# A change to a kernel

A Trainium2 kernel in raw Bass. Each change is traced through the code before it is run; then its result is given, and at the end why.

## The inputs

The reference program's inputs, by name, type and shape:

~~~text
x: float32 [4, 512, 128]
ctx_1024: float32 [4, 77, 128]
itok_BxS_0_1023: int32 [4, 512]
itok_BxS2_0_2047: int32 [4, 77]
mask_Bx1xSxS2_if1: int32 [4, 1, 512, 77]
L0_xattn_W_out: float32 [128, 128]
L0_xattn_b_out: float32 [128]
L0_ffn_W1: float32 [8, 128, 512]
L0_ffn_b1: float32 [8, 512]
L0_ffn_W2: float32 [8, 512, 128]
L0_ffn_b2: float32 [8, 128]
L0_ffn_Wr: float32 [128, 8]
L0_ffn_br: float32 [8]
L1_xattn_W_q: float32 [128, 128]
L1_xattn_b_q: float32 [128]
L1_xattn_W_k: float32 [128, 128]
L1_xattn_b_k: float32 [128]
L1_xattn_W_v: float32 [128, 128]
L1_xattn_b_v: float32 [128]
L1_ffn_router_w: float32 [128, 8]
L1_ffn_router_b: float32 [8]
L1_ffn_sw1: float32 [128, 256]
L1_ffn_sb1: float32 [256]
L1_ffn_sw2: float32 [256, 128]
L1_ffn_sb2: float32 [128]
L1_ffn_rw1: float32 [8, 128, 256]
L1_ffn_rb1: float32 [8, 256]
L1_ffn_rw2: float32 [8, 256, 128]
L1_ffn_rb2: float32 [8, 128]
L2_xattn_q1_w: float32 [128, 128]
L2_xattn_q2_w: float32 [128, 128]
L2_xattn_kv1_w: float32 [256, 128]
L2_xattn_kv2_w: float32 [256, 128]
L2_xattn_proj_w: float32 [128, 128]
L2_xattn_proj_b: float32 [128]
L2_xattn_norm_w: float32 [128]
L2_xattn_lambda_1: float32 [1, 16, 1, 1]
L2_xattn_lambda_2: float32 [1, 16, 1, 1]
L2_ffn_Wg: float32 [128, 8]
L2_ffn_bg: float32 [8]
L2_ffn_W1: float32 [8, 128, 512]
L2_ffn_b1: float32 [8, 512]
L2_ffn_W2: float32 [8, 512, 128]
L2_ffn_b2: float32 [8, 128]
L3_xattn_Wqkv: float32 [384, 128]
L3_xattn_Wout: float32 [128, 128]
L3_xattn_b_out: float32 [128]
L3_xattn_Wgate: float32 [128, 128]
L3_xattn_b_gate: float32 [128]
L3_xattn_gamma: float32 [128]
L3_xattn_beta: float32 [128]
L3_ffn_rms_weight: float32 [128]
L3_ffn_gate_w: float32 [8, 128]
L3_ffn_w1: float32 [8, 448, 128]
L3_ffn_w2: float32 [8, 128, 448]
L3_ffn_w3: float32 [8, 448, 128]
~~~

## The kernel

This version passes the check below. Parts that the changes do not touch are left out, as marked.

~~~python
from contextlib import ExitStack
import numpy as np
import concourse.bass as bass
from concourse import mybir
F32 = mybir.dt.float32
F32R = mybir.dt.float32r
I32 = mybir.dt.int32
ALU = mybir.AluOpType
ACT = mybir.ActivationFunctionType
AX = mybir.AxisListType
P = 128
B, S, K, D = 4, 512, 77, 128
NT = B * S // P
TG = S // P
NG = NT // TG
H, HD = 16, D // 16
RG, HR = 4, 4
E = 8
LN_EPS = 1e-5
# ... lines 20 to 22 left out
NBLK = -(-H * K // P)
BLOCKS = []
# ... lines 25 to 28 left out
VW = HD + 1
NHM = 3 * (NBLK - 1) + BLOCKS[-1][1]
VB = 12
VB_COLUMNS = [min(VB, NHM - i) for i in range(0, NHM, VB)]
# ... lines 33 to 57 left out
def build(nc, x_in, par_in, mask_in, w_in, out):
    ctx = ExitStack()
    def sb(name, shape, dt=F32):
        return ctx.enter_context(nc.sbuf_tensor(name, shape, dt))
    def under(name, widths, skip=()):
        with ExitStack() as freed:
            tensors = []
            for i, n in enumerate(widths):
                if i < len(skip) and skip[i]:
                    freed.enter_context(nc.sbuf_tensor(f"{name}_skip{i}", [P, skip[i]], F32))
                tensors.append(freed.enter_context(nc.sbuf_tensor(f"{name}{i}", [P, n], F32R)))
            return tensors
    def plain_sem(name):
        return ctx.enter_context(nc.semaphore(name))
    roles = {}
    class Signal:
        def __init__(self, role, total):
            sm, base = roles.get(role) or (ctx.enter_context(nc.semaphore(role)), 0)
            self.sem, self.base, self.total = sm, base, total
            roles[role] = (sm, base + total)
        def at(self, n):
            return self.base + n
    def sem(name, total=1):
        return Signal(name, total)
    with ctx:
        X = sb("X", [P, NT, D])
        xn = sb("xn", [P, NT, D])
        x_low = under("x_low", [NT * P])[0]
        xnT = sb("xnT", [P, NT * P])
        x_up = under("x_up", [NT * P])[0]
        qa = sb("qa", [P, NT * P])
        qb = sb("qb", [P, NT * P])
        par = sb("par", [P, NPAR])
        score = sb("score", [P, 3, H, K])
        hT = sb("hT", [P, 2, 4, 512])
        gact = score[:, 0, :, :].rearrange("p h k -> p (h k)")[:, 0:1024].rearrange("p (a n) -> p a n", a=2)
        w_halves_3, x_up_3 = under("gated", [8 * 4 * 112, NT * P], skip=[0, 4 * H * K - 8 * 4 * 112])
        regA = sb("regA", [P, 8192])
        w_halves = under("w_halves", [4 * 512], skip=[4096 + 4 * H * K])[0]
        regB = sb("regB", [P, 11264])
        kb_of = {f"L{i}x": reg[:, at:at + 4 * H * K].rearrange("p (s b h k) -> p s b h k", s=2, b=2, h=H)
                 for i, reg, at in ((0, regB, 4096), (2, regB, 4096), (3, regA, 0))}
        vaug = sb("vaug", [K, B, H + 1, VW])
        vblk = sb("vblk", [P, B, NHM * VW])
# ... lines 102 to 108 stand in the diff
        rstd = sb("rstd", [P, NT])
        vare = sb("vare", [P, NT])
        mhalf = sb("mhalf", [P, NT])
        mx = sb("mx", [P, 3, H])
        rec = sb("rec", [P, 2, H])
        lam = sb("lam", [P, H])
        oc = sb("oc", [P, 2, D])
        oc2 = sb("oc2", [P, 2, D])
        oss = sb("oss", [P, 2])
        osr = sb("osr", [P, 2])
        ocT = sb("ocT", [P, 2, P])
        attT = sb("attT", [P, 2, P])
        fin = sb("fin", [P, 5, D])
        gin = sb("gin", [P, 2, D])
        gdiff = sb("gdiff", [P, 2, D])
# ... lines 124 to 126 left out
        rs = sb("rs", [P, 6, 2 * NT])
        wts = sb("wts", [P, NT, 9])
        ctxn = score[0:K, 0, :, :].rearrange("p h k -> p (h k)")[:, 0:B * D].rearrange("p (b d) -> p b d", b=B)
        PS = ctx.enter_context(nc.psum_tensor("PS", [P, 8, 512], F32))
        def pc(name, rows=P):
            at, n = COLUMN[name]
            return par[0:rows, at:at + n]
        ident = pc("ident")
# ... lines 135 to 141 left out
        v_step = plain_sem("vector_step")
        p_step = plain_sem("pool_step")
# ... lines 144 to 148 left out
            def one(self):
                self.n += 1
                return 1
# ... lines 152 to 172 left out
        def sync_program(sp, last_x_done, x_dones):
# ... lines 174 to 191 left out
                        sp.dma_start(w3[:, e0:e1, :], w_in[f][2][:, e0:e1, :]).then_inc(w_loaded[f][i], 16)
                    sp.dma_start(w2[0:rows, e0:e1, :, :], w_in[f][1][:, e0:e1, :, :]).then_inc(w_loaded[f][i], 16)
            for g in range(NG):
# ... lines 195 to 249 stand in the diff
                for b in range(B):
                    nc.vector.bn_aggr(mv[0:K, b, :], stats[0:K, b, :]).then_inc(v_step, st.one())
                v.wait_ge(v_step, st.n)
                nc.vector.tensor_copy(rs[0:K, 0, 0:B], mv[0:K, 0:B, 1]).then_inc(s_var.sem, 1)
                v.wait_ge(s_rstd.sem, s_rstd.at(1))
                for b in range(B):
                    nc.vector.tensor_scalar(ctxn[:, b, :], pc("ctx", K)[:, b * D:b * D + D], mv[0:K, b, 0:1],
# ... lines 257 to 327 stand in the diff
            rstd_ready = sem("rstd", levels * NG)
            xn_ready = sem("xn", NT)
# ... lines 330 to 333 left out
            def vector(v, st):
                def statistics(level, g):
                    for t in range(TG * g, TG * g + TG):
                        if level == 0:
                            x_ready(v, t)
                            src = X[:, t, :]
                        else:
                            src = xn[:, t, :]
                        if level and second == "rms":
                            nc.vector.scalar_tensor_tensor(fin[:, t % 4, :], src, 1.0, src, ALU.mult, ALU.mult,
                                                                 accum_out=mv[:, t, 1:2]).then_inc(v_step, st.one())
                        else:
                            nc.vector.bn_stats(stats[:, t, :], src).then_inc(v_step, st.one())
                    v.wait_ge(v_step, st.n)
                    if level and second == "rms":
                        nc.vector.tensor_scalar(vare[:, TG * g:TG * g + TG], mv[:, TG * g:TG * g + TG, 1], 1.0 / D,
                                                RMS_EPS, ALU.mult, ALU.add).then_inc(var_ready.sem, 1)
# ... lines 351 to 356 left out
                def apply(level, g):
                    v.wait_ge(rstd_ready.sem, rstd_ready.at(NG * level + g + 1))
                    for t in range(TG * g, TG * g + TG):
                        src = X[:, t, :] if level == 0 else xn[:, t, :]
                        dst = xn[:, t, :] if level == 0 else qa[:, t * D:t * D + D]
# ... lines 362 to 383 left out
            def tensor(pe, route=None):
                for g in range(NG):
                    pe.wait_ge(xn_ready.sem, xn_ready.at(TG * (g + 1)))
                    if g >= 2:
                        read = upper_ready or xT_ready
                        pe.wait_ge(read.sem, read.at(g - 1))
                    for j in range(TG):
                        t = TG * g + j
                        src = xn[:, t, :] if levels == 1 else qa[:, t * D:t * D + D]
                        last = nc.tensor.transpose(PS[:, 4 + g % 2, j * P:j * P + P], src, ident)
                    last.then_inc(xT_psum.sem, 1)
                    if route and g:
                        route(pe, g - 1)
                if route:
                    route(pe, NG - 1)
# ... lines 399 to 415 left out
            def tensor(pe):
                for g in range(NG):
                    pe.wait_ge(xT_ready.sem, xT_ready.at(g + 1))
                    for s in range(n):
                        i = n * g + s
                        if i >= 2:
                            pe.wait_ge(q_used.sem, q_used.at(i - 1))
                        nc.tensor.matmul(PS[:, 6 + i % 2, :], pc(ws[s]), xnT[:, g * 512:g * 512 + 512],
                                         start=True, stop=True).then_inc(q_psum.sem, 1)
# ... lines 425 to 436 left out
            def vector(v, st):
                for g in range(NG):
                    c = slice(g * 512, g * 512 + 512)
                    v.wait_ge(q_psum.sem, q_psum.at(2 * g + 1))
                    nc.vector.tensor_tensor(qa[:, c], PS[:, 6, :], pc("cos"), ALU.mult).then_inc(q_used.sem, 1)
                    v.wait_ge(q_psum.sem, q_psum.at(2 * g + 2))
                    nc.vector.tensor_tensor(qb[:, c], PS[:, 7, :], pc("sin"), ALU.mult).then_inc(q_used.sem, 1)
                    v.wait_ge(q_used.sem, q_used.at(2 * g + 2))
                    nc.vector.tensor_tensor(qa[:, c], qa[:, c], qb[:, c], ALU.add).then_inc(q_ready.sem, 1)
            return dict(tensor=tensor, vector=vector, ready=q_ready, per=1, used=q_used, projections=n)
        def attention_stage(tag, q_ready, q_per, kv):
# ... lines 448 to 483 left out
            def tensor(pe):
                def scores(u):
# ... lines 486 to 491 left out
                    for r in range(RG):
                        last = nc.tensor.matmul(PS[:, r, 0:HR * K], q[s][:, t * P:t * P + P],
                                                kb[:, s, b % 2, HR * r:HR * r + HR, :], start=True, stop=True)
                    last.then_inc(scores_ready.sem, 1)
                def transposes(u):
                    pe.wait_ge(exp_ready.sem, exp_ready.at(u + 1))
                    for i, blocks in enumerate(groups):
# ... lines 499 to 501 left out
                        for j in blocks:
                            w = BLOCKS[j][2]
                            last = nc.tensor.transpose(PS[0:w, 4 + n % 2, (j % 4) * P:(j % 4) * P + P],
                                                       exps_of(u)[:, j * P:j * P + w], ident)
                        last.then_inc(pT_psum.sem, 1)
                def weighted(u):
# ... lines 508 to 510 left out
                    for j, (h0, nh, w) in enumerate(BLOCKS):
# ... lines 512 to 516 left out
                        else:
                            last = nc.tensor.matmul(PS[:, 6, h0 * VW:(h0 + nh) * VW], pT,
                                                    vblk[0:w, b, 3 * j * VW:(3 * j + nh) * VW],
                                                    start=False, stop=j == NBLK - 1)
                    last.then_inc(o_psum.sem, 1)
                def out_transpose(t):
                    pe.wait_ge(o_ready.sem, o_ready.at(t + 1))
                    if t:
                        free = g_in if tag == "L3x" else x_done
                        pe.wait_ge(free.sem, free.at(t))
                    nc.tensor.transpose(PS[:, 7, 0:P], (oc2 if tag == "L2x" else oc)[:, t % 2, :], ident)\
                        .then_inc(oT_psum.sem, 1)
                def out_project(t):
                    pe.wait_ge(oT_ready.sem, oT_ready.at(t + 1))
                    last = nc.tensor.matmul(PS[:, 7, P:2 * P], ocT[:, t % 2, :], pc(f"{tag}_wo"), start=True, stop=True)
                    if tag == "L3x":
                        last = nc.tensor.matmul(PS[:, 7, 2 * P:3 * P], pc("L3x_wo"), ocT[:, t % 2, :],
                                                start=True, stop=True)
                    last.then_inc(y_psum.sem, 1)
                def gate(t):
# ... lines 537 to 543 stand in the diff
                    if u + 2 < units:
                        scores(u + 2)
                    done = after_unit(u)
# ... lines 547 to 554 left out
                    if done is not None and tag == "L3x":
                        gate(done)
            def vector(v, st):
                def maxima(u):
# ... lines 559 to 561 left out
                    dst = score[:, u % 3, :, :]
                    dst4 = dst.rearrange("p (r h) k -> p r h k", r=RG)
                    m = mx[:, u % 3, :]
                    if tag == "L2x":
                        nc.vector.tensor_reduce(m, ps, AX.X, ALU.max).then_inc(v_step, st.one())
                        v.wait_ge(v_step, st.n)
                        nc.vector.tensor_tensor(dst4, ps, m.rearrange("p (r h) -> p r h", r=RG).unsqueeze(3)
                                                .to_broadcast([P, RG, HR, K]), ALU.subtract).then_inc(scores_used.sem, 1)
# ... lines 570 to 577 left out
                    nc.vector.tensor_reduce(m, dst, AX.X, ALU.max).then_inc(to_shift.sem, 1)
                def normalise(u):
# ... lines 580 to 585 left out
                    if tag == "L2x" and s:
                        nc.vector.tensor_tensor(r, r, lam[:, :], ALU.mult).then_inc(v_step, st.one())
# ... lines 588 to 667 left out
            def scalar(a, st):
                def exps(u):
                    ready = scores_used if sets == 2 else shifted
                    a.wait_ge(ready.sem, ready.at(u + 1))
# ... lines 672 to 674 left out
                for u in range(units + sets + (tag == "L3x")):
                    if tag == "L3x" and u >= 2:
                        t = u - 2
                        a.wait_ge(g_in.sem, g_in.at(t + 1))
                        nc.scalar.activation(gin[:, t % 2, :], gin[:, t % 2, :], ACT.Exp, scale=-1.0).then_inc(g_exp.sem, 1)
                    if u < units:
                        for i, blocks in enumerate(groups):
                            n, width = 3 * u + i, len(blocks) * P
# ... lines 683 to 685 left out
                            full = width if blocks[-1] < NBLK - 1 else width - P
                            nc.scalar.activation(hT[:, u % 2, i, 0:full], PS[:, 4 + n % 2, 0:full], ACT.Copy)\
                                .then_inc(*((pT_ready.sem, 1) if full == width else (a_step, st.one())))
                            if full < width:
                                rows = BLOCKS[-1][2]
                                nc.scalar.activation(hT[0:rows, u % 2, i, full:width], PS[0:rows, 4 + n % 2, full:width],
                                                     ACT.Copy).then_inc(pT_ready.sem, 1)
                    if u + 1 < units:
                        exps(u + 1)
            def pool(p, st):
                def spread_keys(b):
# ... lines 697 to 711 stand in the diff
                        if sets == 2 or t > 0:
                            spread_keys(t // TG + 1)
# ... lines 714 to 717 left out
                    if tag == "L2x":
                        p.wait_ge(ss_ready.sem, ss_ready.at(t + 1))
                        nc.gpsimd.tensor_scalar(oss[:, t % 2:t % 2 + 1], oss[:, t % 2:t % 2 + 1], 1.0 / D,
                                                RMS_EPS, ALU.mult, ALU.add).then_inc(p_step, st.one())
                        p.wait_ge(p_step, st.n)
                        nc.gpsimd.tensor_tensor(osr[:, t % 2:t % 2 + 1], oss[:, t % 2:t % 2 + 1], mhalf[:, 0:1],
                                                ALU.pow).then_inc(rms_ready.sem, 1)
            return dict(tensor=tensor, vector=vector, scalar=scalar, pool=pool, x_done=x_done)
        def single_stage(tag, q_ready, kv):
# ... lines 727 to 733 left out
            def tensor(pe):
                def scores(b):
                    pe.wait_ge(q_ready.sem, q_ready.at(b + 1))
                    if b >= 2:
                        pe.wait_ge(shifted.sem, shifted.at(b - 1))
                    for j in range(TG):
                        t = TG * b + j
# ... lines 741 to 746 stand in the diff
                        scores(b + 1)
                    pe.wait_ge(exp_ready.sem, exp_ready.at(b + 1))
                    for j in range(TG):
                        last = nc.tensor.transpose(PS[0:K, 2 + b % 2, j * P:j * P + P], score[:, b % 2, j, :], ident)
                    last.then_inc(pT_psum.sem, 1)
                    pe.wait_ge(pT_ready.sem, pT_ready.at(b + 1))
                    if b >= 2:
                        pe.wait_ge(x_done.sem, x_done.at(TG * (b - 1)))
                    for j in range(TG):
                        last = nc.tensor.matmul(PS[:, 4 + b % 2, j * P:j * P + P], hT[0:K, b % 2, 0, j * P:j * P + P],
                                                v1[:, b, :], start=True, stop=True)
                    last.then_inc(o_psum.sem, 1)
            def vector(v, st):
                def shift(b):
                    v.wait_ge(scores_ready.sem, scores_ready.at(b + 1))
                    ps = PS[:, b % 2, 0:TG * K].rearrange("p (j k) -> p j k", j=TG)
                    m = mx[:, b % 2, 0:TG]
                    nc.vector.tensor_reduce(m, ps, AX.X, ALU.max).then_inc(v_step, st.one())
                    v.wait_ge(v_step, st.n)
                    nc.vector.tensor_tensor(score[:, b % 2, 0:TG, :], ps, m.unsqueeze(2).to_broadcast([P, TG, K]),
                                            ALU.subtract).then_inc(shifted.sem, 1)
                shift(0)
                for b in range(B):
                    if b + 1 < B:
                        shift(b + 1)
                    v.wait_ge(exp_ready.sem, exp_ready.at(b + 1))
                    r = rec[:, b % 2, 0:TG]
                    nc.vector.tensor_reduce(r, score[:, b % 2, 0:TG, :], AX.X, ALU.add).then_inc(v_step, st.one())
                    v.wait_ge(v_step, st.n)
                    nc.vector.reciprocal(r, r).then_inc(v_step, st.one())
                    v.wait_ge(v_step, st.n)
                    v.wait_ge(o_psum.sem, o_psum.at(b + 1))
                    for j in range(TG):
                        t = TG * b + j
                        nc.vector.scalar_tensor_tensor(X[:, t, :], PS[:, 4 + b % 2, j * P:j * P + P], r[:, j:j + 1],
                                                       X[:, t, :], ALU.mult, ALU.add).then_inc(x_done.sem, 1)
            def scalar(a, st):
                def exps(b):
                    a.wait_ge(shifted.sem, shifted.at(b + 1))
                    nc.scalar.activation(score[:, b % 2, 0:TG, :], score[:, b % 2, 0:TG, :], ACT.Exp,
                                         scale=float(D) ** -0.5).then_inc(exp_ready.sem, 1)
# ... lines 788 to 794 left out
        def route_stage(tag, xT_ready):
# ... lines 796 to 807 left out
            def tensor(pe, g):
                pe.wait_ge(xT_ready.sem, xT_ready.at(g + 1))
                for t in range(TG * g, TG * g + TG):
                    last = nc.tensor.matmul(PS[:, 6, t * E:t * E + E], xnT[:, t * P:t * P + P], pc(f"{tag}_wr"),
                                            start=True, stop=True)
                    if t % TG == TG - 1:
                        last.then_inc(logits_psum.sem, 1)
# ... lines 815 to 819 left out
                        nc.tensor.matmul(PS[:, 7, i * P:i * P + P], pc("before"), oh, start=True, stop=True)
# ... lines 821 to 851 left out
            def vector(v, st, middle):
# ... lines 853 to 897 left out
                else:
# ... lines 899 to 928 left out
                    if tag == "L2f":
# ... lines 930 to 935 left out
                        side, step = 0, 1
                        while step < 2 * NT:
                            a, b = rc[:, side, :, :], rc[:, 1 - side, :, :]
                            nc.vector.tensor_copy(b[:, 0:step, :], a[:, 0:step, :]).then_inc(v_step, st.one())
                            nc.vector.tensor_tensor(b[:, step:, :], a[:, step:, :], a[:, 0:2 * NT - step, :], ALU.add).then_inc(v_step, st.one())
                            v.wait_ge(v_step, st.n)
                            side, step = 1 - side, 2 * step
# ... lines 943 to 946 left out
                        nc.vector.tensor_tensor(pos, work, oh12, ALU.mult).then_inc(v_step, st.one())
# ... lines 948 to 953 left out
                        nc.vector.tensor_tensor(work, oh12, both.unsqueeze(2).to_broadcast([P, 2 * NT, E]), ALU.mult).then_inc(v_step, st.one())
# ... lines 955 to 960 left out
                    if tag == "L1f":
                        nc.vector.memset(wts[:, :, E:E + 1], 1.0).then_inc(v_step, st.one())
                        nc.vector.tensor_tensor(wv, pr, eq, ALU.mult).then_inc(w_ready.sem, 1)
                    else:
                        nc.vector.tensor_tensor(w, pr, eq, ALU.mult).then_inc(v_step, st.one())
                        v.wait_ge(v_step, st.n)
                        nc.vector.tensor_tensor(wv, w, over_e(g12), ALU.mult).then_inc(w_ready.sem, 1)
# ... lines 968 to 974 left out
                        other = PS[:, 6 + g % 2, :].rearrange("p (t d) -> p t d", d=D)
                    nc.vector.tensor_tensor(xs, xs, other, ALU.add).then_inc(x_first.sem, 1)
# ... lines 977 to 983 stand in the diff
            w1, w3, w2 = views(tag)
            steps = n_e * NG
# ... lines 986 to 994 left out
            def tensor(pe):
                def hidden(n):
# ... lines 997 to 1003 left out
                    for k in range(chunks):
# ... lines 1005 to 1007 left out
                        for m in range(2 if gated else 1):
                            w_up, w_low = (halves[:, e % 2, m, u, k * rows:(k + 1) * rows] for u in range(2))
                            dst = PS[0:rows, 2 * m + i % banks, :]
                            nc.tensor.matmul(dst, w_up, upper[:, cols], start=True, stop=False)
                            nc.tensor.matmul(dst, w_up, x_low[:, cols], start=False, stop=False)
                            last = nc.tensor.matmul(dst, w_low, upper[:, cols], start=False, stop=True)
                        last.then_inc(h_psum.sem, 1)
                def output(n):
# ... lines 1016 to 1021 left out
                    for j in range(TG):
                        for k in range(chunks):
                            last = nc.tensor.matmul(PS[:, 4 + n % 2, j * P:j * P + P],
                                                    hT[0:rows, n % 2, k, j * P:j * P + P], w2[0:rows, e, k, :],
                                                    start=k == 0, stop=k == chunks - 1)
                    last.then_inc(y_psum.sem, 1)
                nm["tensor"](pe, ro["tensor"])
                hidden(0)
                ro["tensor_counts"](pe)
                for n in range(steps):
                    if n + 1 < steps:
                        hidden(n + 1)
# ... lines 1034 to 1039 stand in the diff
            def scalar(a, st):
                ro["scalar"](a, st)
                for i in range(steps * chunks):
# ... lines 1043 to 1048 stand in the diff
                            a.wait_ge(h_ready.sem, h_ready.at(i - 1))
                        nc.scalar.activation(gact[0:rows, i % 2, :], PS[0:rows, i % 2, :], c["act"]).then_inc(s_ready.sem, 1)
                    else:
# ... lines 1052 to 1054 left out
                        nc.scalar.activation(hT[:, n % 2, k, :], PS[:, i % 4, :], c["act"],
                                             bias=pc(f"{tag}_b1")[:, col:col + 1]).then_inc(h_ready.sem, 1)
            def vector(v, st):
                def gate(n):
                    for k in range(chunks):
                        i = n * chunks + k
                        v.wait_ge(s_ready.sem, s_ready.at(i + 1))
                        if k == 0 and n >= 2:
                            v.wait_ge(y_psum.sem, y_psum.at(n - 1))
                        nc.vector.tensor_tensor(hT[0:rows, n % 2, k, :], gact[0:rows, i % 2, :], PS[0:rows, 2 + i % 2, :],
                                                ALU.mult).then_inc(h_ready.sem, 1)
                ro["vector"](v, st, lambda: gate(0) if gated else None)
                v.wait_ge(ro["w_ready"].sem, ro["w_ready"].at(1))
                for n in range(steps):
                    e, g = n // NG, n % NG
                    if n == 2:
                        v.wait_ge(y_used.sem, y_used.at(2 * TG))
                        if not gated:
                            ro["vector_first"](v)
                        v.wait_ge(x_first.sem, x_first.at(NG))
                    if gated and n + 1 < steps:
                        gate(n + 1)
                    v.wait_ge(y_psum.sem, y_psum.at(n + 1))
                    for j in range(TG):
                        t = TG * g + j
                        if n >= NG:
                            v.wait_ge(y_used.sem, y_used.at(TG * (n - NG) + j + 1))
# ... lines 1082 to 1087 stand in the diff
                    p.wait_ge(h_psum.sem, h_psum.at(chunks * NG * (e - 1)))
                ws = [w1, w3] if gated else [w1]
                for m, w in enumerate(ws):
                    nc.gpsimd.tensor_copy(halves[:, e % 2, m, 0, :], w[:, e, :]).then_inc(p_step, st.one())
                p.wait_ge(p_step, st.n)
                for m, w in enumerate(ws):
                    ins = nc.gpsimd.tensor_tensor(halves[:, e % 2, m, 1, :], w[:, e, :],
                                                  halves[:, e % 2, m, 0, :].bitcast(F32), ALU.subtract)
                    ins.then_inc(*((w_split.sem, 1) if w is ws[-1] else (p_step, st.one())))
                p.wait_ge(p_step, st.n)
            def pool_early(p, st):
                split_weights(p, st, 0)
            def pool(p, st):
                for g in range(NG):
                    p.wait_ge(upper_ready.sem, upper_ready.at(g + 1))
                    p.wait_ge(logits_read.sem, logits_read.at(g + 1))
                    cols = slice(g * 512, g * 512 + 512)
                    nc.gpsimd.tensor_tensor(x_low[:, cols], xnT[:, cols], upper[:, cols].bitcast(F32), ALU.subtract)\
# ... lines 1106 to 1111 stand in the diff
            nc.vector.memset(vaug[:, :, :, HD:VW], 1.0).then_inc(v_step, st.one())
            nc.vector.memset(vaug[:, :, H:H + 1, 0:HD], 0.0).then_inc(v_step, st.one())
            nc.vector.memset(vfull[:, :, 3 * VW:], 0.0).then_inc(v_step, st.one())
            nc.vector.memset(mhalf[:, :], -0.5).then_inc(v_step, st.one())
            v.wait_ge(v_step, st.n)
            v.sem_inc(const_ready, 1)
            v.wait_ge(mask_loaded, 16)
            m = qb[:, 0:NT * K].bitcast(I32).rearrange("p (t k) -> p t k", t=NT)
            nc.vector.tensor_scalar(bound[:, :, :], m, 0, 3.0e38, ALU.not_equal, ALU.mult).then_inc(v_step, st.one())
# ... lines 1121 to 1125 left out
        stages.append(dict(vector=constants_vector, pool=constants_pool))
# ... lines 1127 to 1129 left out
        def tensor_start(pe):
            pe.wait_ge(par_in_1, 16)
        stages.append(dict(tensor=tensor_start))
        def after(sm, base=0):
# ... lines 1134 to 1136 left out
        def add(st):
            stages.append({k: st.get(k) for k in ("tensor", "vector", "scalar", "pool")})
            return st
        x_ready = loaded
# ... lines 1141 to 1159 stand in the diff
            x_ready = after(at["x_done"])
            tag = f"L{layer}f"
            if layer == 3:
# ... lines 1163 to 1169 stand in the diff
            x_ready = after(ff["x_done"], ff["base"])
        final = sem("x_final", NT)
        block = ctx.enter_context(nc.Block())
# ... lines 1173 to 1176 left out
        def _(pe):
            for s in stages:
                if s.get("tensor"):
                    s["tensor"](pe)
        @block.vector
        def _(v):
            st = Steps()
            for s in stages:
                if s.get("vector"):
                    s["vector"](v, st)
            for t in range(NT):
                x_ready(v, t)
                v.sem_inc(final.sem, 1)
# ... lines 1190 to 1202 left out
def bilinear(n_in, n_out):
    scale = n_out / n_in
    inv = 1.0 / scale
    kernel_scale = max(inv, 1.0)
    at = (np.arange(n_out, dtype=np.float64) + 0.5) * inv - 0.5
    x = np.abs(at[None, :] - np.arange(n_in, dtype=np.float64)[:, None]) / kernel_scale
    w = np.maximum(0.0, 1.0 - x)
    total = w.sum(axis=0, keepdims=True)
# ... lines 1211 to 1213 left out
def tables():
    pos = np.arange(128, dtype=np.float64)
    dist = np.abs(pos[None, :] - pos[:, None])
    bias = np.exp(-dist * 0.1) - dist * 0.05
# ... lines 1218 to 1223 left out
    cos = np.cos(ang)[:, d % half].T
    sin = np.sin(ang)[:, d % half].T * np.where(d < half, -1.0, 1.0)[:, None]
    heads = np.arange(P)[:, None] // HD == np.arange(H)[None, :]
    hmask = np.concatenate([(np.arange(P)[:, None] + j * P) // K == h0 + np.arange(min(3, NHM - 3 * j))[None, :]
                            for j, (h0, _, _) in enumerate(BLOCKS)], axis=1)
    wrap = np.arange(K + P)[None, :] % K == np.arange(K)[:, None]
    before = np.arange(P)[:, None] < np.arange(P)[None, :]
    return dict(ident=np.eye(P), heads=heads, headsc=heads * float(HD) ** -0.5, hmask=hmask, wrap=wrap, before=before, ones=np.ones((P, P)), cos=cos, sin=sin, tbias=tb,
                iota=np.tile(np.arange(E), (P, 1)))
# ... lines 1233 to 1244 left out
    ctx = a["ctx_1024"]
# ... lines 1246 to 1250 left out
        ctxT=ctx.transpose(2, 0, 1).reshape(D, B * K), ctx=ctx.transpose(1, 0, 2).reshape(K, B * D),
# ... lines 1252 to 1257 left out
        L2x_k2=kv2[:D].T, L2x_wo=a["L2_xattn_proj_w"].T, L2x_bo=row(a["L2_xattn_proj_b"]),
# ... lines 1259 to 1261 left out
        L3x_v=qkv[2 * D:].T, L3x_wo=a["L3_xattn_Wout"].T, L3x_bo=row(a["L3_xattn_b_out"]),
        L3x_boc=col(a["L3_xattn_b_out"]), L3x_wg=a["L3_xattn_Wgate"].T, L3x_bg=row(a["L3_xattn_b_gate"]),
        L3x_gamma=col(a["L3_xattn_gamma"]), L3x_beta=col(a["L3_xattn_beta"]),
# ... lines 1265 to 1267 left out
    for name, (at, n) in COLUMN.items():
# ... lines 1269 to 1288 left out
    for f, ws in w.items():
# ... lines 1290 to 1299 left out
~~~

## The check

Each version is built for the chip and then run in the instruction-level simulator with its race detector on. The run must end, and the outputs must be finite and agree with the reference within bounds. A version can fail by a data race, a semaphore race, a deadlock, NaN or inf, wrong values, a read of memory that it has not written, or a refusal by the build. The simulator fills memory that was never written with NaN and refuses most reads of bytes that still belong to an earlier tile. The race detector takes semaphore waits and drains, with what follows from them, as order. Queue order serves between TensorE's matmuls and transposes, except in the row-tile case below; on another engine it does not order a compute instruction's write after an earlier compute instruction's read, whatever the distance. It also counts as data races, when nothing orders them, two engines on one PSUM bank and 32-partition quadrant, reads included; two matmuls from different row tiles of one tiling mode into one bank and quadrant; and two Pool instructions in which different Q7 cores both read or both write the same 16 partitions, the cores being counted from each operand's start partition. A wait on an engine's compute instruction covers its earlier compute instructions. Most reads of SBUF or PSUM bytes last written under another tensor's name are refused, padding included.

## Change 1, to the kernel above

~~~diff
--- before.py
+++ after.py
@@ -102,7 +102,8 @@
         vfull = sb("vfull", [P, B, H * VW])
         k1T = sb("k1T", [P, B * K])
         k2T = sb("k2T", [P, B * K])
-        v1 = sb("v1", [K, B, D])
+        k3T = sb("k3T", [P, B * D])
+        v1 = k3T[0:K, :].rearrange("k (b d) -> k b d", b=B)
         bound = regB[:, 0:NT * K].rearrange("p (t k) -> p t k", t=NT)
         stats = sb("stats", [P, NT, 6])
         mv = sb("mv", [P, NT, 2])
@@ -195,55 +196,70 @@
                 sp.wait_ge(last_x_done.sem, last_x_done.at(TG * (g + 1)))
                 sp.dma_start(out[:, TG * g:TG * g + TG, :], X[:, TG * g:TG * g + TG, :]).then_inc(stored, 16)
             sp.wait_ge(stored, 16 * NG)
-        def kv_stages(tag):
+        def kv_stage(tag):
             multi = tag != "L1x"
-            psum_n = {"L0x": 0, "L1x": 2, "L2x": 3, "L3x": 4}[tag]
-            s_psum = sem("kv_psum", psum_n)
-            kT_ready = sem("kT_ready", 1)
-            v_ready = sem("v_ready", 1)
-            vb_psum = sem("vb_psum", len(VB_COLUMNS) if multi else 0)
-            vb_ready = sem("vb_ready", len(VB_COLUMNS) if multi else 0)
-            c_ready = sem("ctx_normalised", 1 if tag == "L3x" else 0)
-            cT_ready = sem("ctx_transposed", 1 if tag == "L3x" else 0)
-            s_var = sem("ctx_variance", 1 if tag == "L3x" else 0)
-            s_rstd = sem("ctx_rstd", 1 if tag == "L3x" else 0)
+            first_k, n_v, first_vb = {"L0x": (0, 0, 1), "L1x": (0, 1, 2), "L2x": (0, 2, 3), "L3x": (1, 3, 4)}[tag]
+            total = first_vb + (len(VB_COLUMNS) if multi else 0)
+            in_psum = total - (tag == "L0x")
+            kv_psum = sem("kv_psum", in_psum)
+            kv_read = sem("kv_read", total)
+            if tag == "L3x":
+                kT_ready = sem("keys_rotated")
+                c_ready = sem("ctx_normalised")
+                s_var = sem("ctx_variance")
+                s_rstd = sem("ctx_rstd")
             keysT = {"L0x": [pc("ctxT")], "L1x": [k1T[:, :]], "L2x": [k1T[:, :], k2T[:, :]], "L3x": [k2T[:, :]]}[tag]
-            def values(pe, bank, ctxT, w):
+            keysW = {"L0x": [], "L1x": ["L1x_wk"], "L2x": ["L2x_k1", "L2x_k2"], "L3x": ["L3x_k", "L3x_kr"]}[tag]
+            valuesW = {"L0x": None, "L1x": "L1x_wv", "L2x": "L2x_v1", "L3x": "L3x_v"}[tag]
+            ctxT = k1T[:, :] if tag == "L3x" else pc("ctxT")
+            def bank(i):
+                return (0 if tag == "L0x" else 6) + i % 2
+            def tensor_ctx(pe):
+                pe.wait_ge(c_ready.sem, c_ready.at(1))
                 for b in range(B):
-                    last = nc.tensor.matmul(PS[0:K, bank, b * D:b * D + D], ctxT[:, b * K:b * K + K], pc(w),
-                                            start=True, stop=True)
-                last.then_inc(s_psum.sem, 1)
-            def tensor_early(pe):
-                if tag == "L0x":
-                    return
+                    last = nc.tensor.transpose(PS[:, bank(0), b * K:b * K + K], ctxn[:, b, :], ident[0:K, 0:K])
+                last.then_inc(kv_psum.sem, 1)
+            def tensor_keys(pe):
                 if tag == "L1x":
                     pe.wait_ge(par_in_2, 16)
-                cT, ws = pc("ctxT"), {"L1x": ["L1x_wk"], "L2x": ["L2x_k1", "L2x_k2"], "L3x": ["L3x_k", "L3x_kr"]}[tag]
-                if tag == "L3x":
-                    pe.wait_ge(c_ready.sem, c_ready.at(1))
-                    for b in range(B):
-                        last = nc.tensor.transpose(PS[:, 3, b * K:b * K + K], ctxn[:, b, :], ident[0:K, 0:K])
-                    last.then_inc(s_psum.sem, 1)
-                    pe.wait_ge(cT_ready.sem, cT_ready.at(1))
-                    cT = k1T[:, :]
-                for i, w in enumerate(ws):
-                    nc.tensor.matmul(PS[:, i, 0:B * K], pc(w), cT, start=True, stop=True).then_inc(s_psum.sem, 1)
-                values(pe, 2, cT, {"L1x": "L1x_wv", "L2x": "L2x_v1", "L3x": "L3x_v"}[tag])
-            def scalar_early(a, st):
-                if tag == "L3x":
-                    a.wait_ge(s_psum.sem, s_psum.at(1))
-                    nc.scalar.activation(k1T[:, :], PS[:, 3, 0:B * K], ACT.Identity, scale=pc("L3x_gamma"),
-                                         bias=pc("L3x_beta")).then_inc(cT_ready.sem, 1)
-            def pool_early(p, st):
-                if tag == "L3x":
-                    p.wait_ge(s_var.sem, s_var.at(1))
-                    nc.gpsimd.tensor_scalar(rs[0:K, 2, 0:B], rs[0:K, 0, 0:B], LN_EPS, None, ALU.add).then_inc(p_step, st.one())
-                    p.wait_ge(p_step, st.n)
-                    nc.gpsimd.tensor_tensor(rs[0:K, 1, 0:B], rs[0:K, 2, 0:B], mhalf[0:K, 0:B], ALU.pow)\
-                        .then_inc(s_rstd.sem, 1)
-            def vector_early(v, st):
-                if tag != "L3x":
-                    return
+                if first_k:
+                    pe.wait_ge(kv_read.sem, kv_read.at(first_k))
+                for i, w in enumerate(keysW):
+                    nc.tensor.matmul(PS[:, bank(first_k + i), 0:B * K], pc(w), ctxT, start=True, stop=True)\
+                        .then_inc(kv_psum.sem, 1)
+            def tensor_values(pe):
+                if n_v >= 2:
+                    pe.wait_ge(kv_read.sem, kv_read.at(n_v - 1))
+                for b in range(B):
+                    last = nc.tensor.matmul(PS[0:K, bank(n_v), b * D:b * D + D], ctxT[:, b * K:b * K + K], pc(valuesW),
+                                            start=True, stop=True)
+                last.then_inc(kv_psum.sem, 1)
+            def tensor_blocks(pe, which):
+                pe.wait_ge(kv_read.sem, kv_read.at(n_v + 1))
+                for i in which:
+                    n = first_vb + i
+                    if n >= 2:
+                        pe.wait_ge(kv_read.sem, kv_read.at(n - 1))
+                    dst = PS[:, bank(n), 0:B * VB * VW].rearrange("p (b c) -> p b c", b=B)
+                    for j in range(4 * i, min(4 * i + 4, NBLK)):
+                        h0, at = BLOCKS[j][0], j * P % K
+                        w = min(3, NHM - 3 * j)
+                        last = nc.tensor.matmul(dst[:, :, 3 * (j % 4) * VW:(3 * (j % 4) + w) * VW],
+                                                pc("wrap", K)[:, at:at + P],
+                                                vaug[:, :, h0:h0 + w, :].rearrange("k b n w -> k b (n w)"),
+                                                start=True, stop=True)
+                    last.then_inc(kv_psum.sem, 1)
+            def scalar_ctx(a, st):
+                a.wait_ge(kv_psum.sem, kv_psum.at(1))
+                nc.scalar.activation(k1T[:, :], PS[:, bank(0), 0:B * K], ACT.Identity, scale=pc("L3x_gamma"),
+                                     bias=pc("L3x_beta")).then_inc(kv_read.sem, 1)
+            def pool_ctx(p, st):
+                p.wait_ge(s_var.sem, s_var.at(1))
+                nc.gpsimd.tensor_scalar(rs[0:K, 2, 0:B], rs[0:K, 0, 0:B], LN_EPS, None, ALU.add).then_inc(p_step, st.one())
+                p.wait_ge(p_step, st.n)
+                nc.gpsimd.tensor_tensor(rs[0:K, 1, 0:B], rs[0:K, 2, 0:B], mhalf[0:K, 0:B], ALU.pow)\
+                    .then_inc(s_rstd.sem, 1)
+            def vector_ctx(v, st):
                 for b in range(B):
                     nc.vector.bn_stats(stats[0:K, b, :], pc("ctx", K)[:, b * D:b * D + D]).then_inc(v_step, st.one())
                 v.wait_ge(v_step, st.n)
@@ -257,71 +273,75 @@
                                             rs[0:K, 1, b:b + 1], ALU.subtract, ALU.mult).then_inc(v_step, st.one())
                 v.wait_ge(v_step, st.n)
                 v.sem_inc(c_ready.sem, 1)
-            def vector(v, st):
-                if tag == "L1x":
-                    v.wait_ge(s_psum.sem, s_psum.at(1))
-                    nc.vector.tensor_scalar(k1T[:, :], PS[:, 0, 0:B * K], pc("L1x_bk"), None, ALU.add)\
-                        .then_inc(kT_ready.sem, 1)
-                    v.wait_ge(s_psum.sem, s_psum.at(2))
-                    nc.vector.tensor_tensor(v1[:, :, :], PS[0:K, 2, :].rearrange("k (b d) -> k b d", b=B),
-                                            pc("L1x_bv", K).unsqueeze(1).to_broadcast([K, B, D]), ALU.add)\
-                        .then_inc(v_ready.sem, 1)
-                    return
+            def vector_keys(v, st):
+                for i, w in enumerate(keysW):
+                    n = first_k + i
+                    src = PS[:, bank(n), 0:B * K]
+                    v.wait_ge(kv_psum.sem, kv_psum.at(n + 1))
+                    if tag == "L1x":
+                        nc.vector.tensor_scalar(k1T[:, :], src, pc("L1x_bk"), None, ALU.add).then_inc(kv_read.sem, 1)
+                    elif tag == "L2x":
+                        nc.vector.tensor_copy((k1T, k2T)[i][:, :], src).then_inc(kv_read.sem, 1)
+                    else:
+                        nc.vector.tensor_tensor((k2T, k3T)[i][:, 0:B * K].rearrange("p (b k) -> p b k", b=B),
+                                                src.rearrange("p (b k) -> p b k", b=B),
+                                                pc(("cos", "sin")[i])[:, 0:K].unsqueeze(1).to_broadcast([P, B, K]),
+                                                ALU.mult).then_inc(kv_read.sem, 1)
+                if tag == "L3x":
+                    v.wait_ge(kv_read.sem, kv_read.at(first_k + 2))
+                    nc.vector.tensor_tensor(k2T[:, :], k2T[:, :], k3T[:, 0:B * K], ALU.add).then_inc(kT_ready.sem, 1)
+            def vector_values(v, st):
                 if tag == "L0x":
                     v.wait_ge(par_in_1, 16)
-                    v.sem_inc(kT_ready.sem, 1)
-                if tag == "L2x":
-                    for i, dst in enumerate((k1T, k2T)):
-                        v.wait_ge(s_psum.sem, s_psum.at(i + 1))
-                        nc.vector.tensor_copy(dst[:, :], PS[:, i, 0:B * K]).then_inc(v_step, st.one())
-                    v.wait_ge(v_step, st.n)
-                    v.sem_inc(kT_ready.sem, 1)
-                if tag == "L3x":
-                    for i, (dst, tab) in enumerate(((k2T, "cos"), (k1T, "sin"))):
-                        v.wait_ge(s_psum.sem, s_psum.at(4))
-                        nc.vector.tensor_tensor(dst[:, :].rearrange("p (b k) -> p b k", b=B),
-                                                PS[:, i, 0:B * K].rearrange("p (b k) -> p b k", b=B),
-                                                pc(tab)[:, 0:K].unsqueeze(1).to_broadcast([P, B, K]), ALU.mult)\
-                            .then_inc(v_step, st.one())
-                    v.wait_ge(v_step, st.n)
-                    nc.vector.tensor_tensor(k2T[:, :], k2T[:, :], k1T[:, :], ALU.add).then_inc(kT_ready.sem, 1)
+                else:
+                    v.wait_ge(kv_psum.sem, kv_psum.at(n_v + 1))
+                if tag == "L1x":
+                    nc.vector.tensor_tensor(v1[:, :, :], PS[0:K, bank(n_v), :].rearrange("k (b d) -> k b d", b=B),
+                                            pc("L1x_bv", K).unsqueeze(1).to_broadcast([K, B, D]), ALU.add)\
+                        .then_inc(kv_read.sem, 1)
+                    return
                 for b in range(B):
-                    if tag == "L0x":
-                        src = pc("ctx", K)[:, b * D:b * D + D]
-                    else:
-                        v.wait_ge(s_psum.sem, s_psum.at(psum_n))
-                        src = PS[0:K, 2, b * D:b * D + D]
+                    src = (pc("ctx", K) if tag == "L0x" else PS[0:K, bank(n_v), :])[:, b * D:b * D + D]
                     nc.vector.tensor_copy(vaug[:, b, 0:H, 0:HD], src.rearrange("k (h d) -> k h d", h=H))\
                         .then_inc(v_step, st.one())
                 v.wait_ge(v_step, st.n)
-                v.sem_inc(v_ready.sem, 1)
-                for i, n in enumerate(VB_COLUMNS):
-                    v.wait_ge(vb_psum.sem, vb_psum.at(i + 1))
-                    by_block = PS[:, i, 0:B * VB * VW].rearrange("p (b n w) -> p b n w", b=B, w=VW)
-                    ms = pc("hmask")[:, VB * i:VB * i + n].unsqueeze(1).unsqueeze(3)
+                v.sem_inc(kv_read.sem, 1)
+            def vector_blocks(v, st, which):
+                for i in which:
+                    n, width = first_vb + i, VB_COLUMNS[i]
+                    v.wait_ge(kv_psum.sem, kv_psum.at(in_psum - total + n + 1))
+                    by_block = PS[:, bank(n), 0:B * VB * VW].rearrange("p (b n w) -> p b n w", b=B, w=VW)
+                    ms = pc("hmask")[:, VB * i:VB * i + width].unsqueeze(1).unsqueeze(3)
                     if i == 0:
                         nc.vector.tensor_tensor(vfull[:, :, 0:3 * VW].rearrange("p b (n w) -> p b n w", w=VW),
                                                 by_block[:, :, 0:3, :], ms[:, :, 0:3, :].to_broadcast([P, B, 3, VW]),
                                                 ALU.mult).then_inc(v_step, st.one())
-                    nc.vector.tensor_tensor(vblk[:, :, VB * i * VW:(VB * i + n) * VW].rearrange("p b (n w) -> p b n w", w=VW),
-                                            by_block[:, :, 0:n, :], ms.to_broadcast([P, B, n, VW]), ALU.mult)\
-                        .then_inc(vb_ready.sem, 1)
-                v.wait_ge(v_step, st.n)
-            def tensor(pe):
-                pe.wait_ge(v_ready.sem, v_ready.at(1))
-                if tag == "L1x":
-                    return
-                for j in range(NBLK):
-                    h0, at, i = BLOCKS[j][0], j * P % K, j // 4
-                    n = min(3, NHM - 3 * j)
-                    dst = PS[:, i, 0:B * VB * VW].rearrange("p (b c) -> p b c", b=B)
-                    last = nc.tensor.matmul(dst[:, :, 3 * (j % 4) * VW:(3 * (j % 4) + n) * VW],
-                                            pc("wrap", K)[:, at:at + P], vaug[:, :, h0:h0 + n, :].rearrange("k b n w -> k b (n w)"),
-                                            start=True, stop=True)
-                    if j % 4 == 3 or j == NBLK - 1:
-                        last.then_inc(vb_psum.sem, 1)
-            early = dict(tensor=tensor_early, vector=vector_early, scalar=scalar_early, pool=pool_early)
-            return early, dict(vector=vector, tensor=tensor), dict(keysT=keysT, kT_ready=kT_ready, vb_ready=vb_ready)
+                        v.wait_ge(v_step, st.n)
+                    dst = vblk[:, :, VB * i * VW:(VB * i + width) * VW].rearrange("p b (n w) -> p b n w", w=VW)
+                    nc.vector.tensor_tensor(dst, by_block[:, :, 0:width, :], ms.to_broadcast([P, B, width, VW]), ALU.mult)\
+                        .then_inc(kv_read.sem, 1)
+            parts = {}
+            def part(step, **engines):
+                for engine, f in engines.items():
+                    parts.setdefault(engine, {})[step] = f
+            if tag == "L3x":
+                part(6, vector=vector_ctx)
+                part(8, tensor=tensor_ctx)
+                part(10, scalar=scalar_ctx)
+            part(10, tensor=tensor_keys, vector=vector_keys)
+            part(12, tensor=tensor_values, vector=vector_values)
+            if multi:
+                part(14, tensor=lambda pe: tensor_blocks(pe, (0, 1)), vector=lambda v, st: vector_blocks(v, st, (0, 1)))
+                part(16, tensor=lambda pe: tensor_blocks(pe, (2,)), vector=lambda v, st: vector_blocks(v, st, (2,)))
+            def tensor_start(pe):
+                tensor_blocks(pe, (0, 1, 2))
+            def vector_start(v, st):
+                vector_values(v, st)
+                vector_blocks(v, st, (0, 1, 2))
+            keys_ready = {"L0x": (kv_read, 1), "L1x": (kv_read, 1), "L2x": (kv_read, 2)}.get(tag)
+            return dict(parts=parts, pool=pool_ctx if tag == "L3x" else None, tensor_start=tensor_start,
+                        vector_start=vector_start, keysT=keysT, kT_ready=keys_ready or (kT_ready, 1),
+                        all_read=(kv_read, total))
         def norm_stage(tag, x_ready, second=None, post=None):
             levels = 2 if second else 1
             var_ready = sem("var", levels * NG)
@@ -537,7 +557,8 @@
                     pe.wait_ge(aT_ready.sem, aT_ready.at(t + 1))
                     nc.tensor.matmul(PS[:, 7, 3 * P:4 * P], attT[:, t % 2, :], pc("L3x_wg"), start=True, stop=True)\
                         .then_inc(g_psum.sem, 1)
-                pe.wait_ge(kv["vb_ready"].sem, kv["vb_ready"].at(len(VB_COLUMNS)))
+                read, n_read = kv["all_read"]
+                pe.wait_ge(read.sem, read.at(n_read))
                 scores(0)
                 scores(1)
                 for u in range(units + sets):
@@ -697,15 +718,16 @@
                     for s in range(sets):
                         if b >= 2:
                             p.wait_ge(scores_ready.sem, scores_ready.at(sets * TG * (b - 1)))
-                        keys = kv["keysT"][s][:, b * K:b * K + K].unsqueeze(1).to_broadcast([P, H, K])
-                        nc.gpsimd.tensor_tensor(kb[:, s, b % 2, :, :], keys, spread.unsqueeze(2).to_broadcast([P, H, K]),
+                        keysT = kv["keysT"][s][:, b * K:b * K + K].unsqueeze(1).to_broadcast([P, H, K])
+                        nc.gpsimd.tensor_tensor(kb[:, s, b % 2, :, :], keysT, spread.unsqueeze(2).to_broadcast([P, H, K]),
                                                 ALU.mult).then_inc(kb_ready.sem, 1)
                 def shift(u):
                     p.wait_ge(to_shift.sem, to_shift.at(u + 1))
                     nc.gpsimd.tensor_tensor(score[:, u % 3, :, :], score[:, u % 3, :, :],
                                             mx[:, u % 3, :].unsqueeze(2).to_broadcast([P, H, K]), ALU.subtract)\
                         .then_inc(shifted.sem, 1)
-                p.wait_ge(kv["kT_ready"].sem, kv["kT_ready"].at(1))
+                keys, n_keys = kv["kT_ready"]
+                p.wait_ge(keys.sem, keys.at(n_keys))
                 spread_keys(0)
                 for t in range(NT):
                     if t % TG == 0 and t // TG + 1 < B:
@@ -741,6 +763,8 @@
                         last = nc.tensor.matmul(PS[:, b % 2, j * K:j * K + K], qa[:, t * P:t * P + P],
                                                 k1T[:, b * K:b * K + K], start=True, stop=True)
                     last.then_inc(scores_ready.sem, 1)
+                read, n_read = kv["all_read"]
+                pe.wait_ge(read.sem, read.at(n_read))
                 scores(0)
                 for b in range(B):
                     if b + 1 < B:
@@ -977,7 +1001,12 @@
             return dict(tensor=tensor, tensor_counts=tensor_counts, tensor_b2=tensor_b2, vector=vector,
                         vector_first=vector_first, scalar=scalar, scalar_b2=scalar_b2, w_ready=w_ready, x_first=x_first,
                         logits=logits_psum)
-        def ffn_stage(tag, nm, ro):
+        def ffn_stage(tag, nm, ro, kv=None):
+            kv_parts = kv["parts"] if kv else {}
+            def kv_part(engine, step, *args):
+                f = kv_parts.get(engine, {}).get(step)
+                if f:
+                    f(*args)
             upper_ready, logits_read, x_first = nm["upper_ready"], ro["logits"], ro["x_first"]
             c = FFNS[tag]
             n_e, chunks, rows, gated = c["experts"], c["chunks"], c["rows"], c["gated"]
@@ -1034,6 +1063,7 @@
                     output(n)
                     if n == 1:
                         ro["tensor_b2"](pe)
+                    kv_part("tensor", n, pe)
                 if tag in w_done:
                     pe.wait_ge(y_used.sem, y_used.at(TG * steps))
                     pe.sem_inc(w_done[tag], 1)
@@ -1043,6 +1073,8 @@
                     n, k = i // chunks, i % chunks
                     if n == 3 and k == 0:
                         ro["scalar_b2"](a, st)
+                    if k == 0:
+                        kv_part("scalar", n, a, st)
                     a.wait_ge(h_psum.sem, h_psum.at(i + 1))
                     if gated:
                         if i >= 2:
@@ -1082,6 +1114,7 @@
                         nc.vector.scalar_tensor_tensor(X[:, t, :], PS[:, 4 + n % 2, j * P:j * P + P],
                                                        wts[:, t, e:e + 1], X[:, t, :], ALU.mult, ALU.add)\
                             .then_inc(y_used.sem, 1)
+                    kv_part("vector", n, v, st)
             def split_weights(p, st, e):
                 p.wait_ge(w_loaded[tag][w_third(tag, e)], 48 if gated else 32)
                 if e >= 2:
@@ -1106,6 +1139,8 @@
                         .then_inc(x_split.sem, 1)
                 for e in range(1, n_e):
                     split_weights(p, st, e)
+                    if e == 3 and kv and kv["pool"]:
+                        kv["pool"](p, st)
             return dict(tensor=tensor, vector=vector, scalar=scalar, pool=pool, pool_early=pool_early, x_done=y_used, base=TG * NG * (n_e - 1))
         stages = []
         def constants_vector(v, st):
@@ -1141,19 +1176,15 @@
         x_dones = []
         for layer in range(4):
             tag = f"L{layer}x"
-            early, late, kv = kv_stages(tag)
-            add(early)
-            post = (pc("L3x_gamma"), pc("L3x_beta")) if layer == 3 else None
-            if layer == 3:
-                nm = add(norm_stage(tag, x_ready, "ln", post))
-            else:
+            if layer == 0:
+                kv = kv_stage(tag)
                 nm = add(norm_stage(tag, x_ready))
-            if layer == 0:
-                add(late)
+                add(dict(tensor=kv["tensor_start"], vector=kv["vector_start"]))
                 at = add(attention_stage(tag, nm["ready"], 1, kv))
             else:
+                nm = add(norm_stage(tag, x_ready, "ln" if layer == 3 else None,
+                                    (pc("L3x_gamma"), pc("L3x_beta")) if layer == 3 else None))
                 pj = add(proj_stage(tag, nm["ready"]))
-                add(late)
                 at = add(single_stage(tag, pj["ready"], kv) if layer == 1 else
                          attention_stage(tag, pj["ready"], pj["per"], kv))
             x_dones.append(at["x_done"])
@@ -1163,7 +1194,8 @@
                 nm = norm_stage(tag, x_ready, "rms", (pc("L3f_rms"), 0.0))
             else:
                 nm = norm_stage(tag, x_ready)
-            ff = ffn_stage(tag, nm, route_stage(tag, nm["ready"]))
+            kv = kv_stage(f"L{layer + 1}x") if layer < 3 else None
+            ff = ffn_stage(tag, nm, route_stage(tag, nm["ready"]), kv)
             add(dict(pool=ff["pool_early"]))
             add({k: nm[k] for k in ("vector", "scalar", "pool")})
             add(ff)
~~~

### Trace

**Step 1. Hunks in order.**
- `v1` becomes a view of rows 0:K of a new `k3T [P, B*D]`.
- `kv_stages` becomes `kv_stage`. It has one PE count `kv_psum`, one read count `kv_read`, banks `6 + i % 2` (0/1 for L0x), and functions registered as parts 6 to 16. `k3T` takes the L3x sine product.
- `attention_stage`: PE waits `all_read` in place of `vb_ready`, and Pool waits a (signal, count) pair, with `keys` renamed `keysT`.
- `single_stage`: new `all_read` wait before `scores(0)`.
- `ffn_stage`: takes `kv` and calls parts after output(n) on PE, before chunk 0 of step n on ScalarE, at the end of step n on VectorE, and after `split_weights(e=3)` on Pool.
- Layer loop: the next layer's K/V work now runs inside the preceding FFN.

**Step 2. Space and the `v1` view.** Does `k3T` add bytes? Old `v1` took B*D = 512 fp32 = 2048 bytes on every partition, and `k3T` takes the same 2048. `v1` has shape [77,4,128], as before. L1x writes all of it before PE reads it. L3x writes `k3T[:, 0:308]` and reads only that range. No growth and no unwritten read.

**Step 3. Counts for L0x.** (0,0,1), total 4, in_psum 3. `vector_values` makes `kv_read` 1. Block 0: n=1, bank 1, VectorE waits `kv_psum.at(3-4+1+1)` = 1. Block 1: n=2, bank 0, PE waits `kv_read.at(1)`. Block 2: n=3, bank 1, PE waits at(2), which is block 0's read. The last increment is 4, matching `all_read`. Banks 0 and 1 meet attention scores only after that wait.

**Step 4. Counts for L1x and L2x.** L1x: keys n=0 in bank 6, values n=1 in bank 7, two reads, total 2. L2x: keys 0 and 1 in banks 6 and 7, values n=2 in bank 6 after at(1), blocks 3, 4, 5 in banks 7, 6, 7. PE first waits at(3), then at(2), at(3), at(4). Each bank's earlier reader is n-2, whose read makes the count n-1. VectorE waits n+1 each time. The numbers agree.

**Step 5. Counts for L3x.** ctx n=0 in bank 6, read by ScalarE (count 1). Keys n=1, 2 go to banks 7 and 6 after `kv_read.at(1)`. Values n=3 go to bank 7 after at(2), and blocks 4, 5, 6 to banks 6, 7, 6. Total is 7. Could VectorE supply count 1 in place of ScalarE? Its first read needs `kv_psum.at(2)`, which PE produces only after waiting `kv_read.at(1)`. That makes the mixed incrementers ordered and leaves no semaphore race. Bases of `kv_read` follow creation order L0x to L3x, which is also execution order.

**Step 6. Banks 6 and 7 against the FFN.** Routing uses PS 6 and 7, and `other = PS[:, 6 + g % 2, :]` is read by VectorE. Could tensor step 8 or 10 overlap those reads? VectorE waits `x_first.at(NG)` at n == 2, so its later `y_used` increments cover them. The PE waits before `output` are left out, but PSUM 4/5 reuse needs `y_used` of step n-2. For L3x, `c_ready` from VectorE step 6 orders it visibly. For L1x and L2x at step 10 the left-out output wait carries it. `scalar_b2` precedes ScalarE's step 3 `h_ready`, which output(3) needs. Nothing printed uses those banks after step 3.

**Step 7. Deadlock at L3x context.** VectorE step 6 increments `s_var` and waits `s_rstd`. Pool reaches `pool_ctx` after `split_weights(3)`, which needs `h_psum` through chunks*4*2, meaning hidden(0..7). PE issues hidden(7) before output(6), so that count does not depend on VectorE passing step 6. Expert 1's split came earlier. Pool then runs two operations and releases VectorE. PE step 8 waits `c_ready`; output(8) needs only the `y_used` of step 6, issued before `vector_ctx`. ScalarE before step 10 waits `kv_psum.at(1)`, issued after output(8), which uses hidden work from step 8. PE's output(9) uses ScalarE's step 9, already done. No cycle.

**Step 8. Later parts.** PE step 10 follows hidden(11), which needs ScalarE step 10, and ScalarE has passed `scalar_ctx` by then. VectorE step 10 waits for PE step 10, whose output(10) needs `y_used` from step 8. Step 12 repeats this. At 14, PE waits for VectorE's values at 12. At 16, block 2 waits for block 0's read at VectorE 14. Each output(n) needs `y_used` only through step n-2, which VectorE issues before its part at step n, so nothing is circular. Step 16 must exist: `steps = n_e * NG`, with E = 8, gives at least 32. The FFNS table itself is left out.

**Step 9. Buffers while the FFN runs.** `ctxn` lies in `score[:, 0]`, where `gact` also lies. Does L2f use `gact`? Only a gated FFN does. The gated tensors are `w_halves_3` and `x_up_3`, named for L3f, and `ro["vector_first"]` belongs to ungated ones. `w_halves` of 4*512 holds two slots, one matrix and two halves, so it is ungated. `stats`, `mv` and `rs` are overwritten at step 6, after routing reached `w_ready`, and `apply`'s reads precede `xn_ready`, which PE awaited. `k1T`, `k2T` and `vblk` had their last readers in attention stages, whose `x_done` precedes the FFN. L3x gets separate `k3T`, so `k1T` is not overwritten while values still read it.

**Step 10. Early key signal.** Pool's attention wait for L2x is now `kv_read` 2, met at L1f step 10. Can `spread_keys(0)` write `regB[:, 4096:9024]` while L1f weights there are live? Pool's queue runs norm L2x first. `norm_stage` has a Pool part, whose body is left out; the ready `rstd` depends on `var_ready` for every group, and the last group needs `x_ready` for tiles 12 to 15, the final `y_used`. Those follow the last output's reads of w2. The same holds for L3x and `regA`. This is the least visible ordering.

**Step 11. Attention entry on PE.** Removing the late K/V stage drops waits before scores in banks 0 to 3. The last FFN reader there is ScalarE, and output(last) waits for its `h_ready`. In `single_stage`, `all_read` covers `k1T` and `v1`. Proj's banks 6 and 7 were last read by VectorE at step 12 or 16, before its final `y_used`.

**Step 12. Same-engine edges and parameters.** `vector_blocks` at i == 0 waits `v_step` after the vfull write. The L3x sum waits `kv_read.at(first_k + 2)` = 3, the second product. `vector_values` waits `v_step` before `sem_inc`. L1x biases are reached through PE's `par_in_2`. The issue of that load is among left-out SP lines; nothing printed ties it to the end of L0f. Operands are legal: one PSUM input per VectorE operation, and Pool only on SBUF.

**Step 13. Weighing.** No count, bank or cycle fails. The riskiest new access is Pool's early `spread_keys(0)`, closed by `norm_stage`'s Pool work depending on `x_ready` before `p.wait_ge(keys.sem, keys.at(n_keys))`. Next is PE's first bank 6 write at step 10, closed by `v.wait_ge(x_first.sem, x_first.at(NG))` with `y_used`. The forecast is a pass, with residual doubt in left-out lines.

Verdict before the run: it passes the check (chance of passing: 84 in 100).

### Result

The version passed the check.

## Why change 1 passed

A near version deadlocked:

~~~text
DeadlockException: Deadlock detected!
simulate(): machine quiescent with 8 timeline(s) still parked — deadlock:
  Core 0: DVE waits for PE, PE waits for DVE.
  Core 0: DVE is stuck at I-8116 (TensorTensor, kernel.py:298): kv_psum (Sem126) is 5 and must be >= 6. PE I-2355 (Matmult, kernel.py:227) would add 1, but comes 793 instructions after I-1411, where PE is stuck; 12 more instructions would add to it.
  Core 0: PE is stuck at I-1411 (EventSemaphore, just before kernel.py:1052): y_used (Sem161) is 52 and must be >= 56. DVE I-8119 (TensorScalarPtr, kernel.py:1113) would add 1, but comes 2 instructions after I-8116, where DVE is stuck; 475 more instructions would add to it.
[cut]
~~~

From that version to this one:

~~~diff
--- before.py
+++ after.py
@@ -103,6 +103,6 @@
         k1T = sb("k1T", [P, B * K])
         k2T = sb("k2T", [P, B * K])
-        k3T = v1_space = sb("k3T", [P, B * D])
-        v1 = v1_space[0:K, :].rearrange("k (b d) -> k b d", b=B)
+        k3T = sb("k3T", [P, B * D])
+        v1 = k3T[0:K, :].rearrange("k (b d) -> k b d", b=B)
         bound = regB[:, 0:NT * K].rearrange("p (t k) -> p t k", t=NT)
         stats = sb("stats", [P, NT, 6])
@@ -201,5 +201,6 @@
             first_k, n_v, first_vb = {"L0x": (0, 0, 1), "L1x": (0, 1, 2), "L2x": (0, 2, 3), "L3x": (1, 3, 4)}[tag]
             total = first_vb + (len(VB_COLUMNS) if multi else 0)
-            kv_psum = sem("kv_psum", total)
+            in_psum = total - (tag == "L0x")
+            kv_psum = sem("kv_psum", in_psum)
             kv_read = sem("kv_read", total)
             if tag == "L3x":
@@ -309,5 +310,5 @@
                 for i in which:
                     n, width = first_vb + i, VB_COLUMNS[i]
-                    v.wait_ge(kv_psum.sem, kv_psum.at(n if tag == "L0x" else n + 1))
+                    v.wait_ge(kv_psum.sem, kv_psum.at(in_psum - total + n + 1))
                     by_block = PS[:, bank(n), 0:B * VB * VW].rearrange("p (b n w) -> p b n w", b=B, w=VW)
                     ms = pc("hmask")[:, VB * i:VB * i + width].unsqueeze(1).unsqueeze(3)
~~~

The place most easily broken is the cumulative count of `kv_psum`. `Signal` takes its base from the declared totals of earlier stages: `roles[role] = (sm, base + total)`. Where a later stage shares the semaphore, a declared total must therefore equal the increments made; this rule comes from the code.

L0x reads `pc("ctx", K)` directly for its values, so PE increments only for its three blocks, while VectorE makes four reads. `in_psum = total - (tag == "L0x")` declares 3, so L1x starts at base 3. Its values wait is `at(2)` = 5, met by 3 + 2 increments. The block wait `in_psum - total + n + 1` gives L0x 1, 2, 3.

The near version declared 4. L0x itself still ran, because its own wait used `n`, but L1x then got base 4 and waited for 6. The message shows exactly that: the TensorTensor has `kv_psum` at 5 and needs 6. I-2355 and 12 more increments remain, which are the 6 of L2x and 7 of L3x. `y_used` at 52 is 13 steps of 4 tiles, so VectorE stands in the step 12 part of L0f, while PE wants 56. PE reaches the L2x increments only after that wait, which closes the cycle. L1x's keys wait, at 5, would likewise have been met one increment late.

The trace in hindsight. The forecast was right. Step 3 decided most of it: total 4, `in_psum` 3 and block 0's wait of 1 recount correctly, as do the reads and banks of steps 4 and 5. What is missing is the carry: step 5 speaks only of "Bases of `kv_read`", and no step sets L1x's `kv_psum` base at 3, the very point where the near version hung. Steps 6, 8 and 10 rested on left-out lines: the output waits, hidden's wait on ScalarE, the FFNS table and the norm's Pool body. Step 12 left the timing of the parameter load open. The pass settles these doubts for the check only; it settles nothing about the chip.

To carry over. When stages share one semaphore through declared totals, check each stage's declared total against its real increments, then compute the next stage's first wait from that base. A stage that declares one increment too many can itself run to its end, as L0x did, and the error then shows in a later stage.
